# A change to a kernel

A Trainium2 kernel in raw Bass for eight cores. Each change is traced through the code before it is run; then its result is given, and at the end why.

## The inputs

From the reference program:

~~~python
kernel_name = 'mk_seq_postln_d2_jaxref_1024_fb6f44'
~~~

The reference program's inputs, by name, type and shape, before any split over the cores:

~~~text
L0_attn_x: float32 [8, 2048, 1024]
L0_attn_W_aiv: float32 [1024, 3072]
L0_attn_decay_bias: float32 [1024]
L0_attn_W_mix: float32 [1024, 1024]
L0_attn_b_mix: float32 [1024]
L0_ffn_packed_weight: int32 [262144]
L0_ffn_weight_scale: float32 [1]
L0_ffn_bias: float32 [1024]
L1_attn_W_qkv: float32 [1024, 3072]
L1_attn_b_qkv: float32 [3072]
L1_attn_W_out: float32 [1024, 1024]
L1_attn_b_out: float32 [1024]
L1_attn_rel_emb_k: float32 [129, 64]
L1_attn_rel_emb_v: float32 [129, 64]
L1_ffn_wqkv: float32 [2, 1024, 1536]
L1_ffn_q_scale: float32 [2, 64]
L1_ffn_k_scale: float32 [2, 64]
L1_ffn_wo: float32 [2, 512, 1024]
L1_ffn_ln_g: float32 [2, 1024]
L1_ffn_ln_b: float32 [2, 1024]
L1_ffn_w1: float32 [2, 1024, 5460]
L1_ffn_b1: float32 [2, 5460]
L1_ffn_w2: float32 [2, 2730, 1024]
L1_ffn_b2: float32 [2, 1024]
~~~

## The kernel

This version passes the check below. Parts that the changes do not touch are left out, as marked.

~~~python
import math
import numpy as np
from contextlib import ExitStack
import concourse.bass as bass
import concourse.mybir as mybir
from concourse.alu_op_type import AluOpType as OP
F32 = mybir.dt.float32
BF16 = mybir.dt.bfloat16
I32 = mybir.dt.int32
AF = mybir.ActivationFunctionType
AX = mybir.AxisListType
D = 1024
T = 2048
NDT = D // 128
NTT = T // 128
# ... lines 16 to 27 left out
class Ctx:
# ... lines 29 to 31 left out
        self.dram = {}
        self.stage_sems = []
    def sem(self, name):
        s = self.nc.alloc_semaphore(name)
        self.stage_sems.append(s)
        return s
# ... lines 38 to 41 left out
    def keep(self, name, shape, dt=F32):
        return self.es.enter_context(self.nc.sbuf_tensor(name, list(shape), dt))
    def local(self, es, name, shape, dt=F32):
        return es.enter_context(self.nc.sbuf_tensor(name, list(shape), dt))
def stage_scan(c):
    nc, dram = c.nc, c.dram
    xt, xb, hb, pm, pb = c.xt, c.xb, c.hb, c.pm, c.pb
# ... lines 49 to 75 left out
    with ExitStack() as es:
# ... lines 77 to 89 left out
        with nc.Block() as block:
            @block.sync
            def _(q):
                q.dma_start(out=c.identf[:], in_=dram["c_id_f32"]).then_inc(id_in, 16)
                for i in range(NTT):
                    q.dma_start(out=xt[i], in_=dram["x"][128 * i:128 * (i + 1), :]).then_inc(x_in[i], 16)
# ... lines 96 to 124 left out
            def _(q):
                q.wait_ge(id_in, 16)
                for i in range(NTT):
                    q.wait_ge(x_in[i], 16)
                    for half in range(2):
# ... lines 130 to 135 left out
                        for k in range(4):
                            j = half * 4 + k
                            t = q.transpose(pm[:, bank * 512 + 128 * k:bank * 512 + 128 * (k + 1)],
                                            xt[i][:, 128 * j:128 * (j + 1)], c.identf[:])
# ... lines 140 to 159 left out
            def _(q):
# ... lines 161 to 165 left out
                for i in range(NTT):
                    q.wait_ge(x_tr, 2 * i + 1)
                    q.activation(out=wide(c.XB[:, 0:4 * T])[:, :, 128 * i:128 * (i + 1)],
                                 in_=wide(pm[:, 512 * (2 * i % 4):512 * (2 * i % 4 + 1)], 128), func=AF.Copy).then_inc(xa_ev)
                def exps(j):
                    q.wait_ge(l_sum, j + 1)
                    q.activation(out=A[j % 3], in_=B[j % 3], func=AF.Relu, bias=c.cmisc[:, 3:4])
                    q.drain()
                    q.activation(out=A[j % 3], in_=A[j % 3], func=AF.Exp, scale=-1.0, bias=c.cmisc[:, 3:4]).then_inc(inv_out)
# ... lines 175 to 177 left out
                for j in range(NDT):
# ... lines 179 to 182 left out
                    for nb in range(NB):
                        t = q.activation(out=a[:, blk(nb)], in_=psum_of(j, "a")[:, blk(nb)], func=AF.Sigmoid, bias=c.dbc[:, j:j + 1])
# ... lines 185 to 194 left out
                    q.activation(out=b, in_=b, func=AF.Sqrt, scale=-1.0, bias=c.cmisc[:, 0:1]).then_inc(a_root)
# ... lines 196 to 201 left out
            def _(q):
# ... lines 203 to 205 left out
                def signal(j):
                    q.wait_ge(i_sig, j + 1)
                    q.wait_ge(v_mm, j + 1)
                    q.tensor_tensor(out=C[j % 3], in0=psum_of(j, "v")[:, 0:T], in1=C[j % 3], op=OP.mult).then_inc(iv_out)
                    q.wait_ge(a_root, j + 1)
                    q.drain()
                    q.scalar_tensor_tensor(out=C[j % 3], in0=B[j % 3], scalar=1e-4, in1=C[j % 3], op0=OP.max, op1=OP.mult).then_inc(s_done)
                def run_decay(j):
                    q.wait_ge(a_ln, j + 1)
                    q.drain()
                    q.tensor_tensor_scan(out=B[j % 3], data0=mask[:], data1=A[j % 3], initial=0.0, op0=OP.mult, op1=OP.add).then_inc(l_sum)
                def states(j):
# ... lines 218 to 220 left out
                    q.tensor_tensor(out=cs, in0=A[j % 3], in1=cs, op=OP.mult).then_inc(w_done)
                    q.drain()
                    q.tensor_tensor_scan(out=cs, data0=mask[:], data1=cs, initial=0.0, op0=OP.mult, op1=OP.add)
# ... lines 224 to 227 left out
                    q.tensor_tensor(out=g3, in0=starts(cd, 63), in1=starts(cs, 63), op=OP.mult)
                    q.tensor_tensor_scan(out=G2[:], data0=G1[:], data1=G1[:], initial=1.0, op0=OP.mult, op1=OP.bypass)
# ... lines 230 to 234 left out
                    q.tensor_tensor(out=G3[:], in0=G3[:], in1=G1[:], op=OP.mult)
# ... lines 236 to 238 left out
                    q.tensor_tensor(out=G2[:], in0=G2[:], in1=G3[:], op=OP.mult)
# ... lines 240 to 245 left out
                    q.tensor_tensor(out=hb[j], in0=cs, in1=cd, op=OP.mult).then_inc(h_done)
# ... lines 247 to 259 left out
                for i in range(NTT):
                    bank = (2 * i + 1) % 4
                    q.wait_ge(x_tr, 2 * i + 2)
                    q.tensor_copy(out=wide(c.XB[:, 4 * T:8 * T])[:, :, 128 * i:128 * (i + 1)],
                                  in_=wide(pm[:, 512 * bank:512 * (bank + 1)], 128)).then_inc(xv_ev)
# ... lines 265 to 285 left out
def wide(ap2d, w=T):
    return ap2d.rearrange("p (d t) -> p d t", t=w)
def row_stats(q, st, src, k):
    q.bn_stats(out=st[:, 6 * k:6 * k + 6], in_=src)
def row_moments(q, st, mv, sc):
# ... lines 291 to 293 left out
    return q.tensor_scalar(out=sc[:, 2:3], in0=mv[:, 0:1], scalar1=-1.0, scalar2=None, op0=OP.mult)
def row_rates(q, c, mv, sc):
    q.activation(out=sc[:, 3:4], in_=mv[:, 1:2], func=AF.Ln, bias=c.cmisc[:, 1:2])
    q.drain()
    q.activation(out=sc[:, 0:1], in_=sc[:, 3:4], func=AF.Exp, scale=-0.5)
    q.drain()
    q.activation(out=sc[:, 1:2], in_=sc[:, 2:3], func=AF.Identity, scale=sc[:, 0:1])
    q.drain()
def stage_mid(c):
    nc, dram = c.nc, c.dram
    xt, hb, pm, pb = c.xt, c.hb, c.pm, c.pb
    ld = c.sem("m_ld")
# ... lines 306 to 319 left out
    xh_ok = c.sem("m_xh")
    xT_in = [c.sem(f"m_xtin{k}") for k in range(3)]
    with ExitStack() as es:
        loc = lambda n, s, d=F32: c.local(es, "m_" + n, s, d)
# ... lines 324 to 338 left out
        xh = [loc(f"xh{k}", (128, D), BF16) for k in range(3)]
        pA = [pm[:, 0:1024], pm[:, 1024:2048]]
        pF = [pb[:, 0:1024], pb[:, 1024:2048]]
        with nc.Block() as block:
            @block.sync
            def _(q):
                def turn_k(t):
# ... lines 346 to 348 left out
                    q.dma_start_transpose(out=wide(kT[t % 2][:], 128), in_=kq[t % 2][:]).then_inc(kT_in[t % 2], 16)
                def turn_x(t):
                    q.wait_ge(xh_ok, t + 1)
                    q.dma_start_transpose(out=wide(c.XB[:])[:, :, 128 * t:128 * (t + 1)], in_=xh[t % 3][:]).then_inc(xT_in[t % 3], 16)
                q.dma_start(out=wsc[:], in_=bass.AP(dram["wscale"].tensor, 0, [[0, 128], [1, 1]])).then_inc(ld, 16)
                for t in range(2):
                    q.dma_start(out=xt[t], in_=dram["x"][128 * t:128 * (t + 1), :]).then_inc(x_in[t], 16)
                q.dma_start(out=fbB[:], in_=bass.AP(dram["fbias"].tensor, 0, [[0, 128], [1, D]])).then_inc(ld, 16)
                for t in range(2, NTT):
                    q.dma_start(out=xt[t], in_=dram["x"][128 * t:128 * (t + 1), :]).then_inc(x_in[t], 16)
                for i in range(2, NTT + 6):
# ... lines 360 to 363 left out
                    if i - 6 >= 8:
                        q.wait_ge(y2, i - 5)
                        q.dma_start(out=bass.AP(dram["sc_xspill"].tensor, ((i - 14) // 2) * 128 * T + (i % 2) * D, [[T, 128], [1, D]]),
                                    in_=xt[i - 6]).then_inc(c.x_part, 16)
# ... lines 368 to 397 left out
            def _(q):
                def first(t):
                    x = xt[t]
# ... lines 401 to 409 left out
                def peaks(t):
# ... lines 411 to 414 left out
                    q.tensor_reduce(out=a[:, 0:1].rearrange("p (a o) -> p a o", a=1), in_=xt[t].rearrange("p (a j) -> p a j", a=1),
# ... lines 416 to 420 left out
                    q.tensor_scalar(out=dq[t % 4][:], in0=a[:, 1:2], scalar1=wsc[:, 0:1], scalar2=1.0 / 127.0, op0=OP.mult, op1=OP.mult)
                    q.drain()
                    q.tensor_scalar(out=rq[t % 2][:], in0=rq[t % 2][:], scalar1=127.0, scalar2=None, op0=OP.mult).then_inc(peak)
                def second(t):
                    q.wait_ge(f_mm, t + 1)
                    q.wait_ge(b_add, t + 1)
                    q.scalar_tensor_tensor(out=xt[t], in0=pF[t % 2], scalar=dq[t % 4][:, 0:1], in1=xt[t], op0=OP.mult, op1=OP.add).then_inc(r2)
                def second_scale(t):
                    x = xt[t]
# ... lines 430 to 437 left out
                q.wait_ge(ld, 32)
# ... lines 439 to 448 left out
            def _(q):
                def norm1(t):
                    q.wait_ge(s1, t + 1)
                    row_rates(q, c, mv1[t % 2], sc1[t % 2])
                    q.activation(out=xt[t], in_=xt[t], func=AF.Identity, scale=sc1[t % 2][:, 0:1], bias=sc1[t % 2][:, 1:2]).then_inc(y1)
                def whole(t):
                    q.wait_ge(peak, t + 1)
                    q.activation(out=Uq[:], in_=xt[t], func=AF.Identity, scale=rq[t % 2][:, 0:1], bias=mg[:, 0:1]).then_inc(u_done)
# ... lines 457 to 459 left out
                    q.activation(out=kq[t % 2][:], in_=Uq[:], func=AF.Identity, bias=mg[:, 1:2]).then_inc(k_done)
                def norm2(t):
# ... lines 462 to 465 left out
                    q.activation(out=xh[t % 3][:], in_=xt[t], func=AF.Identity, scale=sc2[t % 2][:, 0:1], bias=sc2[t % 2][:, 1:2]).then_inc(xh_ok)
                    q.activation(out=xt[t], in_=xt[t], func=AF.Identity, scale=sc2[t % 2][:, 0:1], bias=sc2[t % 2][:, 1:2]).then_inc(y2)
# ... lines 468 to 475 left out
            def _(q):
                q.wait_ge(ld, 32)
                for t in range(NTT):
                    q.wait_ge(u_done, t + 1)
                    q.tensor_tensor(out=xt[t], in0=xt[t], in1=fbB[:], op=OP.add).then_inc(b_add)
# ... lines 481 to 486 left out
def stage_rel_setup(c, VE, tabs):
    nc, dram = c.nc, c.dram
    xb, pm, pb = c.xb, c.pm, c.pb
    ld = c.sem("r_ld")
# ... lines 491 to 502 left out
    tab = c.sem("r_tab")
# ... lines 504 to 510 left out
    with ExitStack() as es:
        loc = lambda n, s, d=BF16: c.local(es, n, s, d)
# ... lines 513 to 534 left out
        with nc.Block() as block:
            @block.sync
            def _(q):
                rk = dram["rel_emb_kT"]
                q.dma_start(out=selq[:], in_=dram["c_selq"]).then_inc(sel_in, 16)
                q.dma_start(out=bqc[:], in_=dram["b_qkvT"]).then_inc(ld, 16)
                q.dma_start(out=pkT[0:64, :], in_=rk).then_inc(ld, 16)
                q.dma_start(out=pkT[64:128, :], in_=rk).then_inc(ld, 16)
# ... lines 543 to 560 left out
            def _(q):
                q.wait_ge(sel_in, 16)
                q.wait_ge(ld, 48)
# ... lines 564 to 568 left out
            def _(q):
# ... lines 570 to 595 left out
                q.wait_ge(tab, 2)
# ... lines 597 to 601 left out
                for n in range(32):
                    tt, half = n // 2, n % 2
                    if n >= 4:
                        q.wait_ge(v_ev, n - 3)
                    for d in range(NDT):
                        t = q.matmul(pm[:, blk(n % 4)], xb[d][:, tt * 128:(tt + 1) * 128], w3[2][d][:, half * 512:(half + 1) * 512],
# ... lines 608 to 610 left out
            def _(q):
# ... lines 612 to 618 left out
                q.wait_ge(tab, 1)
                for n in range(64):
# ... lines 621 to 624 left out
                    if side == 0:
                        q.activation(out=sqb[n % 2][:], in_=pm[:, blk(nb)], func=AF.Square, bias=bq8[:, d8:d8 + 1], scale=0.125).then_inc(sq)
                    else:
                        q.activation(out=sqb[n % 2][:], in_=pm[:, blk(nb)], func=AF.Square, bias=bqc[:, 8 + d8:9 + d8]).then_inc(sq)
                        if nb == 0 and d8 >= 2:
                            q.wait_ge(out_qk[d8 % 2], 16 * (4 + 2 * (d8 // 2)))
                        q.activation(out=st1[d8 % 2][:, blk(nb)], in_=pm[:, blk(nb)], func=AF.Identity, bias=bkl[:, d8:d8 + 1]).then_inc(ev_a)
# ... lines 632 to 639 left out
            def _(q):
                q.wait_ge(ld, 48)
                q.tensor_scalar(out=bq8[:], in0=bqc[:, 0:8], scalar1=0.125, scalar2=None, op0=OP.mult)
                q.tensor_scalar(out=bkl[:], in0=bqc[:, 8:16], scalar1=pkT[:, 0:1], scalar2=None, op0=OP.add)
                q.tensor_scalar(out=bkr[:], in0=bqc[:, 8:16], scalar1=pkT[:, 128:129], scalar2=None, op0=OP.add).then_inc(tab)
                q.tensor_tensor(out=pks[:], in0=pkT[0:64, :], in1=pkT[0:64, :], op=OP.mult).then_inc(tab)
# ... lines 646 to 650 left out
                for n in range(64):
                    side, d8, nb = n // 32, (n % 32) // 4, n % 4
                    if side == 0:
# ... lines 654 to 656 left out
                        q.tensor_scalar(out=st0[d8 % 2][:, blk(nb)], in0=pm[:, blk(nb)], scalar1=0.125, scalar2=bq8[:, d8:d8 + 1],
                                        op0=OP.mult, op1=OP.add).then_inc(ev_v)
# ... lines 659 to 668 left out
                for tt in range(NTT):
                    q.tensor_copy(out=bass.AP(VE[tt], 64, [[1056, 128], [66, 16], [1, 2]]),
# ... lines 671 to 681 left out
                q.tensor_scalar(out=MQS, in0=qn, scalar1=kmx[:, 1:2], scalar2=-1.0, op0=OP.mult, op1=OP.mult).then_inc(n_fin)
# ... lines 683 to 686 left out
                for n in range(32):
                    tt, half = n // 2, n % 2
                    q.wait_ge(v_mm, n + 1)
                    q.tensor_tensor(out=bass.AP(VE[tt], 66 * 8 * half, [[1056, 128], [66, 8], [1, 64]]),
# ... lines 691 to 695 left out
def stage_rel_heads(c, VE, tabs):
    nc, dram = c.nc, c.dram
    XB, xr, hb, pm, pb = c.XB, c.xr, c.hb, c.pm, c.pb
# ... lines 699 to 732 left out
    with ExitStack() as es:
        loc = lambda n, s, d=BF16: c.local(es, n, s, d)
# ... lines 735 to 753 left out
        def a_tile(g, kt, c0, c1):
            base = 8192 * (g % 2) + 512 * kt
            return XB[:, base + c0:base + c1]
        def a_diag(g, qt0, n, shift, p0, p1):
            base = 8192 * (g % 2) + 512 * (qt0 + shift) + 128 * (qt0 % 4)
            return bass.AP(XB, p0 * 16384 + base, [[16384, p1 - p0], [640, n], [1, 128]])
        def tiles4(t, n=4, c0=0):
            return t[:, 128 * c0:128 * (c0 + n)].rearrange("p (t q) -> p t q", t=n)
        with nc.Block() as block:
# ... lines 763 to 1011 left out
            def _(q):
# ... lines 1013 to 1024 left out
                def band_out(g):
# ... lines 1026 to 1031 left out
                    q.tensor_tensor(out=a_diag(g, 4 * qb, 4, 0, 0, 128), in0=tiles4(trp),
                                    in1=bass.AP(low, 0, [[128, 128], [0, 4], [1, 128]]), op=OP.mult)
                    q.tensor_tensor(out=tiles4(Aup[g % 2]), in0=tiles4(trp),
                                    in1=bass.AP(up, 0, [[128, 128], [0, 4], [1, 128]]), op=OP.mult)
# ... lines 1036 to 1048 left out
                def invert(h):
# ... lines 1050 to 1054 left out
                    q.tensor_tensor(out=zr[:, 16:32], in0=zc[:, 16:32], in1=zr[:, 0:16], op=OP.mult).then_inc(z_rec)
                def normalise(h, k):
# ... lines 1057 to 1059 left out
                    q.tensor_tensor(out=u, in0=u, in1=zib[0:64, blk(k)], op=OP.mult)
                    q.drain()
                    t = q.scalar_tensor_tensor(out=hb[h // 2][64 * (h % 2):64 * (h % 2) + 64, blk(k)], in0=lzb[:, blk(k)], scalar=pvZ[64:128, 0:1],
                                               in1=u, op0=OP.mult, op1=OP.add)
# ... lines 1064 to 1078 left out
                        add_bias(g)
                    if g + 3 < NG:
                        qr_out(g + 3, 0)
                    if 0 <= g - 1 < NG:
                        rel_out(g - 1)
                    if 0 <= g - 2 < NG - 1:
                        values_out(g - 2)
                    if g == NG:
                        values_out(g - 1)
                    if g < NG:
                        band_out(g)
                    if g + 3 < NG:
                        qr_out(g + 3, 1)
                    if g >= 6 and g % NQB == 2 and (g - 6) // NQB < NH:
                        invert((g - 6) // NQB)
                    if g >= 8:
                        normalise((g - 8) // NQB, g % NQB)
def qk_weights(c, side, d):
    o = T * (2 * side + d // 2) + 1024 * (d % 2)
    return c.U[:, o:o + 1024]
def load_qk(q, c, L):
    for side in range(2):
        for d in range(4):
            dd = 4 * (1 - side) + d
            q.dma_start(out=qk_weights(c, side, d),
                        in_=bass.AP(c.dram["l1f_wqk"].tensor, (L * 8 + dd) * 128 * 1024, [[1024, 128], [1, 1024]])).then_inc(c.wqk_in[side], 16)
# ... lines 1105 to 1110 stand in the diff
    b_rows = c.sem("r_brows")
    mm = c.sem("r_omm")
    r_done = c.sem("r_odone")
# ... lines 1114 to 1122 stand in the diff
        bB = loc("bB", (96, D))
        part = loc("part", (96, D), BF16)
        brow = loc("brow", (96, D), BF16)
        bone = loc("bone", (96, 128), BF16)
# ... lines 1127 to 1169 stand in the diff
                for d in (6, 7):
                    q.dma_start(out=wo[d], in_=dram["W_out"][128 * d:128 * (d + 1), :]).then_inc(wo_in, 16)
                q.wait_ge(wo_in, 32)
                load_qk(q, c, 0)
                for t in range(NTT):
                    move(t)
                    spill(t)
            @block.tensor
            def _(q):
                def project(t):
                    if t >= 2:
                        q.wait_ge(r_done, t - 1)
                    for half in range(2):
                        for d in range(NDT):
                            q.matmul(pA[t % 2][:, 512 * half:512 * half + 512], hb[d][:, 128 * t:128 * (t + 1)],
                                     wo[d][:, 512 * half:512 * half + 512], start=(d == 0), stop=False)
                    if t == 0:
                        q.wait_ge(b_rows, 1)
                    for half in range(2):
                        m = q.matmul(pA[t % 2][:, 512 * half:512 * half + 512], bone[:], brow[:, 512 * half:512 * half + 512],
                                     start=False, stop=True)
                    m.then_inc(mm)
                q.wait_ge(c.wout_in, 96)
                q.wait_ge(wo_in, 32)
                for t in range(NTT):
                    project(t)
            @block.vector
            def _(q):
                def bias_rows():
                    q.memset(brow[:], 0.0)
                    q.memset(bone[:], 1.0)
                    q.wait_ge(ld, 16)
                    for k in range(3):
                        q.tensor_copy(out=part[:], in_=bB[:])
                        q.drain()
                        r = q.tensor_copy(out=brow[32 * k:32 * k + 1, :], in_=part[32 * k:32 * k + 1, :])
                        if k < 2:
                            q.tensor_tensor(out=bB[:], in0=bB[:], in1=part[:], op=OP.subtract)
                            q.drain()
                    r.then_inc(b_rows)
                def summed(t):
                    x = xt[t]
                    q.wait_ge(mm, t + 1)
                    if t == 8:
                        q.wait_ge(x_back, 64)
                    q.tensor_tensor(out=x, in0=pA[t % 2], in1=x, op=OP.add).then_inc(r_done)
                    q.drain()
                    row_stats(q, st[t % 2], x[:, 0:512], 0)
                    row_stats(q, st[t % 2], x[:, 512:1024], 1)
                    if t >= 2:
                        q.wait_ge(y_done, t - 1)
                    row_moments(q, st[t % 2], mv[t % 2], sc[t % 2]).then_inc(s_done)
                bias_rows()
                q.memset(xs[0][0:1, :], 0.0)
                for t in range(NTT):
                    summed(t)
            @block.scalar
            def _(q):
# ... lines 1228 to 1238 stand in the diff
def stage_shift(c):
    nc, xt, pm, pb = c.nc, c.xt, c.pm, c.pb
    xh_ok = [c.sem(f"s_xh{k}") for k in range(2)]
    x_tr = c.sem("s_xtr")
    lo_ev = c.sem("s_lo")
    hi_ev = c.sem("s_hi")
    with ExitStack() as es:
        xh = [c.local(es, f"s_xh{k}", (128, D), BF16) for k in range(4)]
        xlo = [pm[:, 512 * k:512 * k + 256].bitcast(BF16) for k in range(4)]
        xhi = [pb[:, 512 * k:512 * k + 256].bitcast(BF16) for k in range(4)]
        with nc.Block() as block:
            @block.gpsimd
            def _(q):
                load_qk(q, c, 1)
                for t in range(1, NTT, 2):
                    if t >= 4:
                        q.wait_ge(x_tr, t - 3)
                    q.tensor_copy(out=xh[t % 4][:], in_=xt[t]).then_inc(xh_ok[1])
            @block.tensor
            def _(q):
                for t in range(NTT):
                    q.wait_ge(xh_ok[t % 2], t // 2 + 1)
                    if t >= 4:
                        q.wait_ge(lo_ev, t - 3)
                        q.wait_ge(hi_ev, t - 3)
                    for d in range(NDT):
                        m = q.matmul((xlo, xhi)[d // 4][t % 4][:, 128 * (d % 4):128 * (d % 4 + 1)], xh[t % 4][:, 128 * d:128 * (d + 1)], c.identb[:],
# ... lines 1266 to 1268 left out
            def _(q):
                def halve(t):
                    if t >= 4:
                        q.wait_ge(x_tr, t - 3)
                    q.tensor_copy(out=xh[t % 4][:], in_=xt[t]).then_inc(xh_ok[0])
                halve(0)
                q.memset(wide(c.U[:, 4 * T:8 * T])[:, :, 0:1], 0.0)
                halve(2)
                for t in range(NTT):
                    n = 128 if t < NTT - 1 else 127
                    q.wait_ge(x_tr, t + 1)
                    q.tensor_copy(out=wide(c.U[:, 4 * T:8 * T])[:, :, 128 * t + 1:128 * t + 1 + n],
                                  in_=wide(xhi[t % 4], 128)[:, :, 0:n]).then_inc(hi_ev)
# ... lines 1282 to 1284 left out
            def _(q):
                for t in range(NTT):
                    q.wait_ge(x_tr, t + 1)
                    q.activation(out=wide(c.XB[:, 0:4 * T])[:, :, 128 * t:128 * (t + 1)],
                                 in_=wide(xlo[t % 4], 128), func=AF.Copy).then_inc(lo_ev)
def stage_rel_attention(c):
    with ExitStack() as es:
        loc = lambda n, s, d=BF16: c.local(es, n, s, d)
        VE = [loc(f"VE{t}", (128, 1056)) for t in range(NTT)]
        tabs = {"pekE": loc("pekE", (64, 256)), "Ct": loc("Ct", (128, 66)), "pvZ": loc("pvZ", (128, 1), F32),
                "zbuf": loc("zbuf", (1, 512)), "low": loc("low", (128, 128)), "up": loc("up", (128, 128))}
        stage_rel_setup(c, VE, tabs)
        c.end_of_block()
        stage_rel_heads(c, VE, tabs)
def stage_layer(c, L):
    P = f"l{L}_"
    with ExitStack() as es:
        loc = lambda n, s, d=BF16: c.local(es, P + n, s, d)
        gbc = loc("gbc", (128, NDT), F32)
        bbc = loc("bbc", (128, NDT), F32)
        b1c = loc("b1c", (128, 44), F32)
        u = [c.U[:, T * k:T * (k + 1)] for k in range(8)]
        hsh = c.xb[0:4] + u[4:8]
        wb = [loc("w1b0", (128, 2048))]
        w1_in = [c.sem(P + f"w1in{k}") for k in range(2)]
        with ExitStack() as ev:
            V = [c.R0[:, 520 * t:520 * (t + 1)] for t in range(NTT - 1)] + [c.local(ev, P + "V", (128, 520), BF16)[:]]
            stage_qkv_rotary(c, P, L, hsh, u, V, gbc, bbc, b1c, wb)
            stage_attention_out(c, P, L, V, hsh, gbc, bbc, wb, w1_in)
        wb.append(loc("w1b1", (128, 2048)))
        stage_ffn(c, P, L, hsh, b1c, wb, w1_in)
def stage_qkv_rotary(c, P, L, hsh, u, V, gbc, bbc, b1c, wb):
    nc, dram = c.nc, c.dram
    hb, pm, pb = c.hb, c.pm, c.pb
# ... lines 1319 to 1324 stand in the diff
    sq = c.sem(P + "sq")
    nsum = c.sem(P + "nsum")
    nrow = c.sem(P + "nrow")
    inv = c.sem(P + "inv")
    hilo = c.sem(P + "hilo")
    rot = c.sem(P + "rot")
    cosp = c.sem(P + "cosp")
    sinp = c.sem(P + "sinp")
    rsum = c.sem(P + "rsum")
    spread = c.sem(P + "spread")
    done = c.sem(P + "done")
    v_mm = c.sem(P + "vmm")
    v_ev = c.sem(P + "vev")
    with ExitStack() as es:
        loc = lambda n, s, d=BF16: c.local(es, P + n, s, d)
        T1 = [c.xb[4], c.xb[5]]
        T2 = [c.xb[6], c.xb[7]]
        qsc = loc("qsc", (128, 4), F32)
        rotm = loc("rotm", (128, 128))
        w2 = [[qk_weights(c, k, d) for d in range(4)] for k in range(2)]
        wv = c.R1
        rawb = [wb[0][:, 512 * k:512 * (k + 1)] for k in range(3)]
        sqb = [loc(f"sqb{k}", (128, 512)) for k in range(2)]
        t1 = [loc(f"t1_{k}", (128, 512), F32) for k in range(2)]
        t2 = [loc(f"t2_{k}", (128, 512), F32) for k in range(2)]
        nr = loc("nr", (8, 512), F32)
        ihl = [loc(f"ihl{k}", (40, 512)) for k in range(2)]
        rps = [pb[:, 0:512], pb[:, 512:1024]]
        nps = pb[0:8, 1024:1536]
        sps = pb[:, 1536:2048]
        def out_tile(n):
            return hb[(4 if n < 16 else 0) + n % 4][:, blk((n // 4) % 4)]
        with nc.Block() as block:
            @block.sync
            def _(q):
# ... lines 1360 to 1367 stand in the diff
                for half in range(2):
                    for k in range(22):
                        n, p0 = (128, 0) if k < 21 else (42, 64 * (1 - half))
                        q.dma_start(out=b1c[p0:p0 + n, 22 * half + k:22 * half + k + 1],
                                    in_=col(dram["l1f_b1"], L * 5460 + half * 2730 + 128 * k, n)).then_inc(c.lay_in, 16)
                q.wait_ge(c.lay_in, 16 * 60 * (L + 1))
            @block.gpsimd
            def _(q):
                q.dma_start(out=wv[:], in_=bass.AP(dram["l1f_wv"].tensor, L * 128 * 4096, [[4096, 128], [1, 4096]])).then_inc(wv_in, 16)
                def straight(n):
                    nb = (n // 4) % 4
                    q.wait_ge(raw, n + 1)
                    if n >= 2:
                        q.wait_ge(rsum, n - 1)
                    q.tensor_tensor(out=t1[n % 2][:], in0=rawb[n % 3], in1=T1[n // 16][:, blk(nb)], op=OP.mult).then_inc(cosp)
                def both(n):
                    q.wait_ge(cosp, n + 1)
                    q.wait_ge(sinp, n + 1)
                    q.tensor_tensor(out=out_tile(n), in0=t1[n % 2][:], in1=t2[n % 2][:], op=OP.add).then_inc(rsum)
                q.wait_ge(tab, 1)
# ... lines 1388 to 1393 stand in the diff
            def _(q):
                def rotate(n):
                    q.wait_ge(raw, n + 1)
                    if n >= 2:
                        q.wait_ge(sinp, n - 1)
                    q.matmul(rps[n % 2], rotm[:], rawb[n % 3], start=True, stop=True).then_inc(rot)
                def norm_sum(n):
                    q.wait_ge(sq, n + 1)
                    if n % 4 == 0 and n:
                        q.wait_ge(nrow, n // 4)
                    q.matmul(nps, c.selfq[:, 8 * (n % 4):8 * (n % 4) + 8], sqb[n % 2][:], start=(n % 4 == 0), stop=(n % 4 == 3)).then_inc(nsum)
                def spread_inv(m, d):
                    if d == 0:
                        q.wait_ge(hilo, m + 1)
                    if m or d:
                        q.wait_ge(done, 4 * m + d)
                    q.matmul(sps, c.sel8h[0:40, 128 * d:128 * (d + 1)], ihl[m % 2][:], start=True, stop=True).then_inc(spread)
                q.wait_ge(rot_in, 16)
                for n in range(32):
                    side, nb, d4 = n // 16, (n // 4) % 4, n % 4
                    if n % 16 == 0:
                        q.wait_ge(c.wqk_in[side], 64 * (L + 1))
                    if n >= 4:
                        q.wait_ge(sq, n - 3)
                    for d in range(NDT):
# ... lines 1419 to 1429 left out
                for tt in range(NTT):
                    if tt < 4:
                        q.wait_ge(sq, 29 + tt)
                    else:
                        q.wait_ge(v_ev, tt - 3)
                    for d in range(NDT):
                        t = q.matmul(pm[:, blk(tt % 4)], hsh[d][:, tt * 128:(tt + 1) * 128], wv[:, d * 512:(d + 1) * 512],
                                     start=(d == 0), stop=(d == NDT - 1))
                    t.then_inc(v_mm)
                    if tt < 8:
                        spread_inv((24 + tt) // 4, (24 + tt) % 4)
            @block.scalar
            def _(q):
                def invert(m):
                    q.wait_ge(nrow, m + 1)
                    q.activation(out=nr[:], in_=nr[:], func=AF.Ln, scale=65536.0)
# ... lines 1446 to 1448 left out
                    q.activation(out=nr[:], in_=nr[:], func=AF.Exp, scale=-0.5, bias=c.cmisc[0:8, 2:3]).then_inc(inv)
# ... lines 1450 to 1461 left out
                for tt in range(NTT):
                    q.wait_ge(v_mm, tt + 1)
                    q.activation(out=V[tt].rearrange("p (h e) -> p h e", e=65)[:, :, 0:64],
                                 in_=pm[:, blk(tt % 4)].rearrange("p (h e) -> p h e", e=64), func=AF.Copy).then_inc(v_ev)
            @block.vector
            def _(q):
                def clip(m):
                    q.wait_ge(nsum, 4 * m + 4)
                    if m:
                        q.wait_ge(inv, m)
                    q.tensor_scalar(out=nr[:], in0=nps, scalar1=1e-24, scalar2=None, op0=OP.max).then_inc(nrow)
                def split(m):
                    q.wait_ge(inv, m + 1)
                    if m >= 2:
                        q.wait_ge(spread, 4 * (m - 1))
                    q.tensor_copy(out=ihl[m % 2][0:8, :], in_=nr[:])
                    q.drain()
                    q.tensor_tensor(out=ihl[m % 2][32:40, :], in0=nr[:], in1=ihl[m % 2][0:8, :], op=OP.subtract).then_inc(hilo)
                def turn(n):
                    nb = (n // 4) % 4
                    q.wait_ge(rot, n + 1)
                    if n >= 2:
                        q.wait_ge(rsum, n - 1)
                    q.tensor_tensor(out=t2[n % 2][:], in0=rps[n % 2], in1=T2[n // 16][:, blk(nb)], op=OP.mult).then_inc(sinp)
                def scale(n):
# ... lines 1487 to 1511 stand in the diff
    if k < 21:
        q.dma_start(out=wb[k % 2][:, 0:16 * M], in_=bass.AP(c.dram["l1f_w1"].tensor, base, [[16 * M, 128], [1, 16 * M]])).then_inc(w1_in[k % 2], 16)
    else:
        w = wb[k % 2][:, 0:8 * 106].rearrange("p (d m) -> p d m", m=106)
        for half in range(2):
            q.dma_start(out=w[:, :, 64 * half:64 * half + M],
                        in_=bass.AP(c.dram["l1f_w1"].tensor, base + 8 * M * half, [[16 * M, 128], [M, 8], [1, M]])).then_inc(w1_in[k % 2], 16)
def stage_attention_out(c, P, L, V, hsh, gbc, bbc, wb, w1_in):
    nc, dram = c.nc, c.dram
    XB, U, xt, hb, pm, pb = c.XB, c.U, c.xt, c.hb, c.pm, c.pb
    identb = c.identb
    NS = NTT * LH3
    END = NS + 64
    NPB, NPT, NSB, LAG = 4, 6, 3, 6
    FIRST = (142, 146, 150)
    sc_mm = c.sem(P + "asc")
    sc_min = c.sem(P + "amin")
    p_exp = c.sem(P + "aexp")
    pt_in = [c.sem(P + f"apt{k}") for k in range(NPT)]
    p_tr = c.sem(P + "aptr")
    pt_a = c.sem(P + "apta")
    av = c.sem(P + "aav")
    o_ev = c.sem(P + "aoev")
    o_in = [c.sem(P + f"aoin{k}") for k in range(2)]
    wo_in = c.sem(P + "woin")
# ... lines 1537 to 1543 left out
    def tiles(n):
        tt = n // LH3
        return list(range(max(0, tt - 4), tt + 1))
# ... lines 1547 to 1563 left out
    with ExitStack() as es:
        loc = lambda n, s, d=BF16: c.local(es, P + n, s, d)
# ... lines 1566 to 1569 left out
        PT = [U[:, 640 * k:640 * (k + 1)] for k in range(NPT)]
        sb = [U[:, 3840 + 1280 * k:3840 + 1280 * (k + 1)].bitcast(F32) for k in range(NSB)]
        ri = [loc(f"ri{k}", (128, 4), F32) for k in range(2)]
        ob = [U[:, 7680:8192], loc("ob", (128, 512))[:]]
# ... lines 1574 to 1577 left out
        sc = [small[:, 52 + 4 * k:56 + 4 * k] for k in range(2)]
# ... lines 1579 to 1583 left out
        with nc.Block() as block:
            @block.sync
            def _(q):
# ... lines 1587 to 1593 left out
                def turn_out(t):
                    q.wait_ge(o_ev, 2 * t + 2)
                    q.dma_start_transpose(out=XB[:, 4 * T:8 * T].rearrange("p (d t) -> p d t", d=4)[:, :, 128 * t:128 * (t + 1)],
                                          in_=ob[t % 2]).then_inc(o_in[t % 2], 16)
                def turn_normed(t, half):
                    q.wait_ge(n_done, 2 * t + 1 + half)
                    to = XB[:, 0:4 * T] if half == 0 else U[:, 4 * T:8 * T]
# ... lines 1601 to 1612 left out
            def _(q):
                def scores(n):
                    tt, h = n // LH3, n % LH3
# ... lines 1616 to 1619 left out
                    lq = hb[h // 2][r0:r0 + 64, 128 * tt:128 * (tt + 1)]
# ... lines 1621 to 1633 left out
                def values(n):
                    tt, h = n // LH3, n % LH3
# ... lines 1636 to 1640 left out
                    for i, kt in enumerate(ks):
                        t = q.matmul(op[half % 2][:, 65 * (h % 4):65 * (h % 4) + 65], PT[n % NPT][:, 128 * i:128 * (i + 1)],
                                     V[kt][:, 65 * h:65 * h + 65], start=(i == 0), stop=(i == len(ks) - 1))
                    t.then_inc(av)
                def project(t, half):
# ... lines 1646 to 1650 left out
                    for d in range(4):
                        m = q.matmul(wp, XB[:, T * (4 + d) + 128 * t:T * (4 + d) + 128 * (t + 1)], wo[d][:, o:o + 512],
# ... lines 1653 to 1677 left out
            def _(q):
                def least(n):
# ... lines 1680 to 1683 left out
                    q.tensor_tensor_reduce(out=sb[n % NSB][:, 0:w], in0=S[n % 2][:, 0:w], in1=cn[:, 640 - w:640], scale=1.0, scalar=1e30,
                                           op0=OP.add, op1=OP.min, accum_out=mn[:, n % 4:n % 4 + 1]).then_inc(sc_min)
                def o_norm(half):
# ... lines 1687 to 1692 left out
                    q.tensor_tensor(out=ob[(half // 2) % 2][:, 256 * (half % 2):256 * (half % 2) + 256].rearrange("p (h e) -> p h e", e=64),
                                    in0=o4[:, :, 0:64], in1=bass.AP(ri[half % 2], 0, [[4, 128], [1, 4], [0, 64]]), op=OP.mult).then_inc(o_ev)
                def summed(t, half):
                    o = 512 * (1 - half)
                    q.wait_ge(w_mm, 2 * t + half + 1)
                    q.tensor_tensor(out=xt[t][:, o:o + 512], in0=wp, in1=xt[t][:, o:o + 512], op=OP.add).then_inc(r_done)
                def scaled(t):
                    q.drain()
                    row_stats(q, st[t % 4], xt[t][:, 0:512], 0)
# ... lines 1702 to 1705 left out
                    row_moments(q, st[t % 4], mv[t % 2], sc[t % 2]).then_inc(s_done)
                def gains(t0, t1, d):
# ... lines 1708 to 1710 left out
                    m = q.tensor_scalar(out=hsh[d][:, 128 * t0:128 * t1], in0=hsh[d][:, 128 * t0:128 * t1],
                                        scalar1=gbc[:, d:d + 1], scalar2=bbc[:, d:d + 1], op0=OP.mult, op1=OP.add)
# ... lines 1713 to 1739 left out
            def _(q):
# ... lines 1741 to 1746 left out
                def expo(n):
# ... lines 1748 to 1751 left out
                    q.activation(out=Pb[n % NPB][:, 0:w], in_=sb[n % NSB][:, 0:w], func=AF.Exp, scale=-1.0,
                                 bias=mn[:, n % 4:n % 4 + 1]).then_inc(p_exp)
                def rates(t):
                    q.wait_ge(s_done, t + 1)
                    row_rates(q, c, mv[t % 2], sc[t % 2])
                    if t >= 2:
                        q.wait_ge(hn_in[t % 2], 32 * (t // 2))
                def normed(t, half):
                    src = xt[t][:, 0:512] if half == 0 else hs[t % 2][:]
                    q.activation(out=hn[t % 2][:, 512 * half:512 * (half + 1)], in_=src, func=AF.Identity,
                                 scale=sc[t % 2][:, 0:1], bias=sc[t % 2][:, 1:2]).then_inc(n_done)
# ... lines 1763 to 1773 left out
            def _(q):
# ... lines 1775 to 1777 left out
                for t in range(NTT):
# ... lines 1779 to 1783 left out
                    q.dma_start(out=hs[t % 2][1:113, :], in_=xt[t][0:112, 512:1024]).then_inc(hs_in[t % 2], 16)
                    q.dma_start(out=hs[t % 2][113:128, :], in_=xt[t][112:127, 512:1024]).then_inc(hs_in[t % 2], 16)
                    if t:
                        q.dma_start(out=hs[t % 2][0:1, :], in_=xt[t - 1][127:128, 512:1024]).then_inc(hs_in[t % 2], 16)
def stage_ffn(c, P, L, hsh, b1c, wb, w1_in):
    nc, dram = c.nc, c.dram
    xt, hb, xb, pm, pb = c.xt, c.hb, c.xb, c.pm, c.pb
# ... lines 1791 to 1805 left out
    with ExitStack() as es:
        loc = lambda n, s, d=BF16: c.local(es, P + n, s, d)
# ... lines 1808 to 1812 left out
        sc = [loc(f"fsc{k}", (128, 4), F32) for k in range(2)]
        gg = [c.U[:, T * k:T * (k + 1)] for k in range(4)] + hb + xb[4:8] + gx
# ... lines 1815 to 1818 left out
        def w2_tile(half, k):
# ... lines 1820 to 1822 left out
            a = c.XB if n < 16 else c.U
            o = 512 * n if n < 16 else 4 * T + 512 * (n - 16)
            return a[:, o:o + 512]
        with nc.Block() as block:
            @block.gpsimd
            def _(q):
# ... lines 1829 to 1834 left out
                def add_staged(t):
                    if L == 0:
                        q.tensor_tensor(out=xt[t], in0=xt[t], in1=stg, op=OP.add).then_inc(b_add)
                    else:
                        q.wait_ge(y_in, 16 * (t + 1))
                        q.tensor_tensor(out=xt[t], in0=xt[t], in1=stg, op=OP.add).then_inc(b_add)
# ... lines 1841 to 1843 left out
                for k in range(2, NHT3):
# ... lines 1845 to 1849 left out
                    elif k < 6:
                        for t in range(4 * k - 8, 4 * k - 4):
                            m = q.tensor_tensor(out=xt[t], in0=xt[t], in1=stg, op=OP.add)
# ... lines 1853 to 1863 left out
            def _(q):
                q.dma_start(out=stg, in_=bass.AP(dram["l1f_b2"].tensor, L * D, [[0, 128], [1, D]])).then_inc(b_in, 16)
                if L == 1:
# ... lines 1867 to 1869 left out
                    for t in range(NTT):
                        q.wait_ge(y_done, t + 1)
                        q.dma_start(out=dram["y"][128 * t:128 * (t + 1), :], in_=xt[t]).then_inc(y_out, 16)
# ... lines 1873 to 1921 left out
            def _(q):
                for k in range(NHT3):
# ... lines 1924 to 1927 left out
                    for nb in range(NB):
                        t = q.activation(out=gg[k][0:M, blk(nb)], in_=pm[0:M, blk(nb)], func=AF.Gelu, bias=b1c[0:M, 22 + k:23 + k])
                    t.then_inc(g_act)
                if L == 1:
                    for t in range(NTT):
                        q.wait_ge(s_done, t + 1)
                        row_rates(q, c, mv[t % 2], sc[t % 2])
                        q.activation(out=xt[t], in_=xt[t], func=AF.Identity, scale=sc[t % 2][:, 0:1], bias=sc[t % 2][:, 1:2]).then_inc(y_done)
            @block.vector
            def _(q):
                for k in range(NHT3 - 1):
# ... lines 1939 to 1941 left out
                    q.scalar_tensor_tensor(out=gg[k][0:M, 0:T], in0=pb[0:M, 0:T], scalar=b1c[0:M, k:k + 1],
                                           in1=gg[k][0:M, 0:T], op0=OP.add, op1=OP.mult).then_inc(a_out)
                k, M = NHT3 - 1, rows_of(NHT3 - 1)
                q.wait_ge(g_act, NHT3)
                q.scalar_tensor_tensor(out=gg[k][0:M, 0:T], in0=pm[64:64 + M, 0:T], scalar=b1c[64:64 + M, k:k + 1],
                                       in1=gg[k][0:M, 0:T], op0=OP.add, op1=OP.mult).then_inc(a_out)
                q.wait_ge(b_add, NTT + L)
                for n in range(NS):
                    t, half = n % NTT, n // NTT
                    x = xt[t][:, 512 * half:512 * (half + 1)]
                    q.wait_ge(o_mm, n + 1)
                    q.tensor_tensor(out=x, in0=bank[n % 8], in1=x, op=OP.add).then_inc(o_out)
                    if L == 1 and half == 1:
                        q.drain()
                        row_stats(q, st[t % 2], xt[t][:, 0:512], 0)
# ... lines 1957 to 1959 left out
                        row_moments(q, st[t % 2], mv[t % 2], sc[t % 2]).then_inc(s_done)
# ... lines 1961 to 1969 left out
def _mk_b3_consts():
# ... lines 1971 to 1980 left out
    scale = np.concatenate([sh, sh], axis=1)
    cosq = (np.cos(freqs) * scale).T.astype(np.float32)
    sinq = (np.sin(freqs) * scale).T.astype(np.float32)
    cosk = (np.cos(freqs) / scale).T.astype(np.float32)
    sink = (np.sin(freqs) / scale).T.astype(np.float32)
# ... lines 1986 to 2014 left out
def build_program():
# ... lines 2016 to 2018 left out
    with es:
# ... lines 2020 to 2094 left out
        c.xt = [c.X[:, D * t:D * (t + 1)] for t in range(NTT)]
        c.xr = [c.X[:, T * j:T * (j + 1)] for j in range(NDT)]
        c.XB = c.keep("xb", (128, NDT * T), BF16)
        c.xb = [c.XB[:, T * j:T * (j + 1)] for j in range(NDT)]
# ... lines 2099 to 2112 left out
        c.pm = es.enter_context(nc.psum_tensor("pm", [128, T], F32))
        c.pb = es.enter_context(nc.psum_tensor("pb", [128, T], F32))
# ... lines 2115 to 2124 left out
        with ExitStack() as er:
# ... lines 2126 to 2138 left out
            c.U = c.local(er, "u", (128, NDT * T), BF16)
# ... lines 2140 to 2196 left out
~~~

## The check

Each version is built for the chip and then run in the instruction-level simulator with its race detector on. The run must end, and the outputs must be finite and agree with the reference within bounds. A version can fail by a data race, a semaphore race, a deadlock, NaN or inf, wrong values, a read of memory that it has not written, or a refusal by the build. The simulator fills memory that was never written with NaN and refuses most reads of bytes that still belong to an earlier tile.

## Change 1, to the kernel above

~~~diff
--- before.py
+++ after.py
@@ -1105,6 +1105,7 @@
 def stage_rel_out(c):
     nc, dram = c.nc, c.dram
     xt, hb, pm = c.xt, c.hb, c.pm
+    NX = 6
     x_back = c.sem("r_xback")
     ld = c.sem("r_old")
     wo_in = c.sem("r_woin")
@@ -1114,9 +1115,9 @@
     s_done = c.sem("r_os")
     xh_ok = c.sem("r_oxh")
     y_done = c.sem("r_oy")
-    xs_in = [c.sem(f"r_oxs{k}") for k in range(3)]
-    lo_in = [c.sem(f"r_olo{k}") for k in range(4)]
-    hi_in = [c.sem(f"r_ohi{k}") for k in range(3)]
+    xs_in = [c.sem(f"r_oxs{k}") for k in range(NX)]
+    lo_in = [c.sem(f"r_olo{k}") for k in range(NX)]
+    hi_in = [c.sem(f"r_ohi{k}") for k in range(NX)]
     with ExitStack() as es:
         loc = lambda n, s, d=F32: c.local(es, "ro_" + n, s, d)
         wo = [out_weights(c, d) for d in range(NDT)]
@@ -1127,43 +1128,42 @@
         st = [loc(f"st{k}", (128, 12)) for k in range(2)]
         mv = [loc(f"mv{k}", (128, 2)) for k in range(2)]
         sc = [loc(f"sc{k}", (128, 4)) for k in range(2)]
-        xh = [loc(f"xh{k}", (128, D), BF16) for k in range(4)]
-        xs = [loc(f"xs{k}", (128, 512), BF16) for k in range(3)]
+        xh = [loc(f"xh{k}", (128, D), BF16) for k in range(NX)]
+        xs = [c.XB[:, 4 * T + 512 * k:4 * T + 512 * (k + 1)] for k in range(NX)]
         pA = [pm[:, 0:1024], pm[:, 1024:2048]]
         def moves(t):
-            return 48 * (t // 3 + 1) - (16 if t % 3 == 0 else 0)
+            return 48 * (t // NX + 1) - (16 if t % NX == 0 else 0)
         with nc.Block() as block:
             @block.sync
             def _(q):
                 def turn_lo(t):
                     q.wait_ge(xh_ok, t + 1)
-                    q.dma_start_transpose(out=wide(c.XB[:, 0:4 * T])[:, :, 128 * t:128 * (t + 1)], in_=xh[t % 4][:, 0:512]).then_inc(lo_in[t % 4], 16)
+                    q.dma_start_transpose(out=wide(c.XB[:, 0:4 * T])[:, :, 128 * t:128 * (t + 1)], in_=xh[t % NX][:, 0:512]).then_inc(lo_in[t % NX], 16)
                 def turn_hi(t):
-                    q.wait_ge(xs_in[t % 3], moves(t))
-                    q.dma_start_transpose(out=wide(c.U[:, 4 * T:8 * T])[:, :, 128 * t:128 * (t + 1)], in_=xs[t % 3][:]).then_inc(hi_in[t % 3], 16)
+                    q.wait_ge(xs_in[t % NX], moves(t))
+                    q.dma_start_transpose(out=wide(c.U[:, 4 * T:8 * T])[:, :, 128 * t:128 * (t + 1)], in_=xs[t % NX][:]).then_inc(hi_in[t % NX], 16)
                 q.dma_start(out=bB[:], in_=bass.AP(dram["b_out"].tensor, 0, [[0, 96], [1, D]])).then_inc(ld, 16)
                 q.wait_ge(wo_in, 32)
                 for j in range(4):
                     q.dma_start(out=c.xr[4 + j], in_=bass.AP(dram["sc_xspill"].tensor, j * 128 * T, [[T, 128], [1, T]])).then_inc(x_back, 16)
-                for i in range(NTT + 2):
+                for i in range(NTT + 3):
                     if i < NTT:
                         turn_lo(i)
-                    if i >= 2:
-                        turn_hi(i - 2)
-                for k in range(4):
-                    q.wait_ge(lo_in[k], 16 * (NTT // 4))
-                for k in range(3):
-                    q.wait_ge(hi_in[k], 16 * ((NTT - k + 2) // 3))
+                    if i >= 3:
+                        turn_hi(i - 3)
+                for k in range(NX):
+                    q.wait_ge(lo_in[k], 16 * ((NTT - k + NX - 1) // NX))
+                    q.wait_ge(hi_in[k], 16 * ((NTT - k + NX - 1) // NX))
             @block.gpsimd
             def _(q):
                 def move(t):
                     q.wait_ge(xh_ok, t + 1)
-                    if t >= 3:
-                        q.wait_ge(hi_in[t % 3], 16 * (t // 3))
-                    q.dma_start(out=xs[t % 3][1:113, :], in_=xh[t % 4][0:112, 512:1024]).then_inc(xs_in[t % 3], 16)
-                    q.dma_start(out=xs[t % 3][113:128, :], in_=xh[t % 4][112:127, 512:1024]).then_inc(xs_in[t % 3], 16)
+                    if t >= NX:
+                        q.wait_ge(hi_in[t % NX], 16 * (t // NX))
+                    q.dma_start(out=xs[t % NX][1:113, :], in_=xh[t % NX][0:112, 512:1024]).then_inc(xs_in[t % NX], 16)
+                    q.dma_start(out=xs[t % NX][113:128, :], in_=xh[t % NX][112:127, 512:1024]).then_inc(xs_in[t % NX], 16)
                     if t:
-                        q.dma_start(out=xs[t % 3][0:1, :], in_=xh[(t - 1) % 4][127:128, 512:1024]).then_inc(xs_in[t % 3], 16)
+                        q.dma_start(out=xs[t % NX][0:1, :], in_=xh[(t - 1) % NX][127:128, 512:1024]).then_inc(xs_in[t % NX], 16)
                 def spill(t):
                     q.wait_ge(y_done, t + 1)
                     q.dma_start(out=bass.AP(dram["sc_y"].tensor, t * 128 * D, [[D, 128], [1, D]]), in_=xt[t]).then_inc(c.x_spill, 16)
@@ -1228,11 +1228,11 @@
                 def norm(t):
                     q.wait_ge(s_done, t + 1)
                     row_rates(q, c, mv[t % 2], sc[t % 2])
-                    if t >= 4:
-                        q.wait_ge(lo_in[t % 4], 16 * (t // 4))
-                        q.wait_ge(xs_in[(t - 4) % 3], moves(t - 4))
-                        q.wait_ge(xs_in[(t - 3) % 3], moves(t - 3))
-                    q.activation(out=xh[t % 4][:], in_=xt[t], func=AF.Identity, scale=sc[t % 2][:, 0:1], bias=sc[t % 2][:, 1:2]).then_inc(xh_ok)
+                    if t >= NX:
+                        q.wait_ge(lo_in[t % NX], 16 * (t // NX))
+                        q.wait_ge(xs_in[(t - NX) % NX], moves(t - NX))
+                        q.wait_ge(xs_in[(t - NX + 1) % NX], moves(t - NX + 1))
+                    q.activation(out=xh[t % NX][:], in_=xt[t], func=AF.Identity, scale=sc[t % 2][:, 0:1], bias=sc[t % 2][:, 1:2]).then_inc(xh_ok)
                     q.activation(out=xt[t], in_=xt[t], func=AF.Identity, scale=sc[t % 2][:, 0:1], bias=sc[t % 2][:, 1:2]).then_inc(y_done)
                 for t in range(NTT):
                     norm(t)
@@ -1319,6 +1319,7 @@
     ld = c.sem(P + "ld")
     rot_in = c.sem(P + "rotin")
     tab = c.sem(P + "tab")
+    tab_in = [c.sem(P + f"tabin{k}") for k in range(2)]
     wv_in = c.sem(P + "wvin")
     mm = c.sem(P + "mm")
     raw = c.sem(P + "raw")
@@ -1360,8 +1361,8 @@
                 q.dma_start(out=qsc[:], in_=dram["l1f_qk"][128 * L:128 * (L + 1), :]).then_inc(ld, 16)
                 q.dma_start(out=rotm[:], in_=dram["c_rot"]).then_inc(rot_in, 16)
                 for k, (a, b) in enumerate((("c_cosk", "c_sink"), ("c_cosq", "c_sinq"))):
-                    q.dma_start(out=T1[k], in_=dram[a]).then_inc(ld, 16)
-                    q.dma_start(out=T2[k], in_=dram[b]).then_inc(ld, 16)
+                    q.dma_start(out=T1[k], in_=dram[a]).then_inc(tab_in[k], 16)
+                    q.dma_start(out=T2[k], in_=dram[b]).then_inc(tab_in[k], 16)
                 for j in range(NDT):
                     q.dma_start(out=gbc[:, j:j + 1], in_=col(dram["l1f_lng"], L * D + 128 * j)).then_inc(c.lay_in, 16)
                     q.dma_start(out=bbc[:, j:j + 1], in_=col(dram["l1f_lnb"], L * D + 128 * j)).then_inc(c.lay_in, 16)
@@ -1388,6 +1389,8 @@
                 for n in range(34):
                     if n >= 2:
                         both(n - 2)
+                    if n == 16:
+                        q.wait_ge(tab, 2)
                     if n < 32:
                         straight(n)
             @block.tensor
@@ -1487,25 +1490,29 @@
                     q.wait_ge(spread, n + 1)
                     q.wait_ge(rsum, n + 1)
                     q.tensor_tensor(out=out_tile(n), in0=out_tile(n), in1=sps, op=OP.mult).then_inc(done)
-                q.wait_ge(ld, 80)
-                for k, f in ((0, 1.0), (1, -8.0)):
+                def table(k, f):
+                    q.wait_ge(tab_in[k], 32)
                     q.tensor_scalar(out=T1[k], in0=T1[k], scalar1=qsc[:, 2 * k:2 * k + 1], scalar2=f, op0=OP.mult, op1=OP.mult)
-                    t = q.tensor_scalar(out=T2[k], in0=T2[k], scalar1=qsc[:, 2 * k + 1:2 * k + 2], scalar2=f, op0=OP.mult, op1=OP.mult)
-                t.then_inc(tab)
-                for tt in range(NTT):
-                    q.memset(V[tt].rearrange("p (h e) -> p h e", e=65)[:, :, 64:65], 1.0)
+                    q.tensor_scalar(out=T2[k], in0=T2[k], scalar1=qsc[:, 2 * k + 1:2 * k + 2], scalar2=f, op0=OP.mult, op1=OP.mult).then_inc(tab)
                 for k in range(2):
                     q.memset(ihl[k][:], 0.0)
+                q.wait_ge(ld, 16)
+                table(0, 1.0)
                 q.drain()
                 for n in range(1, 40):
-                    if n >= 8 and n % 4 == 0:
-                        split((n - 8) // 4)
+                    if n >= 7 and n % 4 == 3:
+                        split((n - 7) // 4)
                     if n >= 8:
                         scale(n - 8)
                     if n < 33:
                         turn(n - 1)
                         if n % 4 == 0:
                             clip(n // 4 - 1)
+                    if n == 10:
+                        table(1, -8.0)
+                        for tt in range(NTT):
+                            q.memset(V[tt].rearrange("p (h e) -> p h e", e=65)[:, :, 64:65], 1.0)
+                        q.drain()
 def load_w1(q, c, L, k, wb, w1_in):
     M = 128 if k < 21 else 42
     base = L * D * 5460 + k * 128 * 2048
~~~

### Trace

1. The diff, in order.
   - `stage_rel_out`: `NX = 6`; semaphore lists `xs_in`, `lo_in` and `hi_in` go from 3/4/3 to 6 each.
   - `xh` goes from 4 to 6 local tiles. `xs` goes from 3 local tiles to 6 views of `c.XB[:, 4 * T + 512 * k:...]`, that is XB columns 8192 to 11264. `moves` uses NX.
   - Sync: ring indices by NX, `turn_hi` lags by 3, and the final waits are recomputed.
   - Gpsimd `move`: indices by NX. Scalar `norm`: waits and indices by NX.
   - `stage_qkv_rotary`: new `tab_in[0..1]`; table loads leave `ld`.
   - Gpsimd: `q.wait_ge(tab, 2)` at n == 16.
   - Vector: tables split into `table(0)` and `table(1)`, V memsets moved to n == 10, `split` moved from n % 4 == 0 to n % 4 == 3.

2. Do the counts on `xs_in` match `moves`? `move(0)` issues two DMAs (32) and the others three (48). `moves(0)` = 48 - 16 = 32; `moves(1)` = 48; `moves(6)` = 96 - 16 = 80 = 32 + 48; `moves(12)` = 144 - 16 = 128 = 32 + 48 + 48; `moves(15)` (slot 3, third use) = 144. All equal the totals issued, so each is reached only when every DMA has landed.

3. Is `xh` reused too early? `norm(6)` writes slot 0 and waits `lo_in[0]` at 16 (`turn_lo(0)`), `xs_in[0]` at `moves(0)` = 32, and `xs_in[1]` at `moves(1)` = 48. The last covers `move(1)`, which reads row 127 of `xh[0]`. `norm(15)`, slot 3: `lo_in[3]` at 32 (t = 3, 9), `moves(9)` = 96 and `moves(10)` = 96. Every reader is covered.

4. Is `xs` reused too early? `move(6)` waits `hi_in[0]` at 16, set by `turn_hi(0)`; `move(12)` waits for 32. Row 0 of `xs[0]` for t = 0 comes from the vector memset. That stands before `summed(0)`, which drains before the `s_done` that leads to `xh_ok` and so to `move(0)` and `turn_hi(0)`. Written before read.

5. Could the longer lag hang? `turn_hi(i-3)` follows `turn_lo(i)`, which needs `xh_ok` i+1. `norm(t)` needs at most `move(t-5)`, hence `turn_hi(t-11)`, issued after `turn_lo(t-8)`: already norm'd. The loop ends at i = 18, giving `turn_hi(15)`. Final waits: k = 0: 21//6 = 3 uses, 48; k = 3: 18//6 = 3; k = 4: 17//6 = 2; k = 5: 16//6 = 2. They match t = 0..15. No cycle.

6. Does anything else hold XB columns 8192 to 11264 in this stage? `turn_lo` writes XB 0 to 4T; `load_qk` writes U 0 to 4T; `turn_hi` writes U 4T to 8T. The weights 0 to 5, awaited through `c.wout_in`, and `wo[6]`, `wo[7]` are placed by `out_weights`, whose body is left out, so their place stays open. The next stage loads T1 there only after the final `hi_in` waits. Local space changes by +2 tiles of 2048 bytes and -3 tiles of 1024, net +1024 bytes per partition; the total cannot be formed. Both transposes still issue from sync alone, so the two-stream corruption that the Trainium skill's "DMA: Bandwidth & Descriptors" describes gains no second stream here.

7. Tables. `qsc` alone is now counted in `ld` in the printed lines, and vector waits 16. `table(0)` waits `tab_in[0]` = 32 (two loads), scales T1[0] and T2[0], and increments `tab` to 1; gpsimd waits 1 before n = 0. `table(1)` raises `tab` to 2 and gpsimd waits for it before `straight(16)`, the first reader of T1[1]. Vector's own first read of T2[1] is `turn(16)` at n = 17, after `table(1)` at n = 10 and its drain. The two sources are ordered with their readers.

8. Does `table(1)` at n = 10 block anyone? Its only wait is `tab_in[1]` 32, fed by sync without dependence on vector. V memsets touch column 64 of each head, while scalar writes columns 0:64 after the later `v_mm`; no overlap.

9. The moved `split`. Before, n in 8, 12, ..., 36 called m = 0..7, eight groups for 32 tiles. After, the condition is `n >= 7 and n % 4 == 3` over `range(1, 40)`. By hand: n = 7 gives m = 0; 11 gives 1; 15 gives 2; 35 gives (35-7)//4 = 7; and 39, which is inside the range and has 39 % 4 = 3, gives (39-7)//4 = 8. That is a ninth call.

10. Early trips: `split(0)` at n = 7 needs `inv` 1, which needs `nrow` 1 from `clip(0)` at n = 4: fine. `split(2)` at n = 15 needs `spread` 4, whose fourth spread needs `done` 3 from `scale(2)` at n = 10: fine. `split(7)` at n = 35 needs `clip(7)` at n = 32: fine.

11. Can `split(8)` proceed? It starts with `q.wait_ge(inv, m + 1)`, so `inv` must reach 9. `inv` is incremented once at the end of `invert(m)`, which starts with `q.wait_ge(nrow, m + 1)`. `nrow` rises only in `clip`, called `if n < 33` and `n % 4 == 0`: n = 4, 8, ..., 32, eight times. A ninth `invert` would need `nrow` = 9, so `inv` stops at 8. The calls to `invert` are in left-out scalar lines, but if they call it once for each group, `nrow` caps the count at 8. `clip(8)` would itself need `nsum` 36, and `norm_sum` is one per tile, 32 in all.

12. Effect: at n = 39 vector waits for `inv` >= 9 before `scale(31)` is issued. The last output tile is never scaled, and vector never reaches the end of the block, so the other engines cannot leave the stage either. This happens already for layer 0 on every schedule.

13. Weighing. The rings of six count correctly and the tables are ordered. The unseen place of `wo[6]` and `wo[7]` and the extra 1024 bytes are only possibilities. The ninth `split` is certain and leads to a wait that nothing meets. The forecast is a hang in the first rotary stage.

Verdict before the run: it deadlocks (chance of passing: 3 in 100).

### Result

The version deadlocked.

~~~text
DeadlockException: Deadlock detected!
simulate(): machine quiescent with 5 timeline(s) still parked — deadlock:
  Core 0: DVE is stuck at I-17832 (EventSemaphore, just before kernel.py:1480): l0_inv (Sem123) is 8 and must be >= 9. Everything found on this core that adds to it has run; ACT I-17522 (Activation, kernel.py:1452) is the last in program order.
  Core 0: ACT is stuck at I-17846 (EventSemaphore, just before kernel.py:1759): barrier_Pool_Activation_PE_DVE_SP_release (Sem97) is 0 and must be >= 1. PL I-17855 (EventSemaphore, just before kernel.py:1783) would add 4, but comes 1 instruction after I-17854, where PL is stuck; 7 more instructions would add to it.
  Core 0: PL is stuck at I-17854 (EventSemaphore, just before kernel.py:1783): barrier_Pool_Activation_PE_DVE_SP_gather (Sem96) is 3 and must be >= 4. DVE I-17849 (Drain, just after kernel.py:1492) would add 1, but comes 9 instructions after I-17832, where DVE is stuck; 28 more instructions would add to it.
  Core 0: SP is stuck at I-17852 (EventSemaphore, just before kernel.py:1599): barrier_Pool_Activation_PE_DVE_SP_release (Sem97) is 0 and must be >= 1. PL I-17855 (EventSemaphore, just before kernel.py:1783) would add 4, but comes 1 instruction after I-17854, where PL is stuck; 7 more instructions would add to it.
  ... the rest is left out
~~~

## Trying a fix

Steps 9 and 11 of the trace found this. `l0_inv` is 8 and DVE wants 9, the `q.wait_ge(inv, m + 1)` of `split(8)`, called at n = 39. The repair must leave out that ninth call and keep the eight earlier ones at n = 7 to 35.

~~~diff
--- before.py
+++ after.py
@@ -1501,5 +1501,5 @@
                 q.drain()
                 for n in range(1, 40):
-                    if n >= 7 and n % 4 == 3:
+                    if 7 <= n < 39 and n % 4 == 3:
                         split((n - 7) // 4)
                     if n >= 8:
~~~

`split` now runs at n = 7, 11, ..., 35, for m = 0 to 7, matching the eight increments of `inv`. At n = 39 only `scale(31)` is left, so DVE reaches the barrier. The early order of `split` and both table waits are kept, and no count or space changes. What remains is a fault that the hang hid: values from the reused XB columns, or something later in layer 0 or layer 1. Chance of passing: 90 in 100.

The patched version passed the check.

The pass confirms that the ninth call was the fault, and that the rings of six and the split tables satisfy the check through both layers; the patched version was not run on a chip. The patch cures the fault: it removes only `split(8)`, for which no group exists. It adds no wait and gives up no overlap, and the change keeps its earlier `split`.

## Why change 1 failed

The rule that decides the case is that a wait for at least a count ends only if that many increments can arrive without depending on the wait itself; here the code and the message give eight for a wait that asks for nine. Before the change, `n >= 8 and n % 4 == 0` was kept to eight calls by the end of `range(1, 40)`, since the next match would be 40. A chip would hang too: the Trainium skill's "Debugging Trainium Hangs" lists an unsatisfiable semaphore wait as a cause of hangs.

The trace in hindsight. The forecast before the run of the change was right. Steps 9 and 11 decided it, and both hold; step 12 placed the stop in layer 0.

Step 11 lacked the scalar lines that call `invert`, but with one call for each group the cap through `nrow` made them unnecessary. Step 6 left two doubts resting on unprinted code: where `out_weights` puts `wo[6]` and `wo[7]`, and whether the extra 1024 bytes fit. The patched version has the same ring and the same tiles, so the check found no fault in either.

To carry over. When the phase of a modulo-guarded call in a software-pipelined loop is moved earlier, recount the calls up to the loop's last trip, and compare the highest wait value with the total number of increments.
